# A change to a kernel

A Trainium2 kernel in Tile. Each change is traced through the code before it is run; then its result is given, and at the end why.

## The inputs

From the reference program:

~~~python
kernel_name = 'mk_gnn_preln_d1_gnn_r8_c1a144'
def setup_inputs(seed: int=0):
    np.random.seed(seed)
    _w = jnp.asarray
    def _rec_inputs():
        import jax
        import jax.numpy as jnp
        _gk = jax.random.key(seed)
        x = -0.0005121 + 1.001 * jax.random.normal(jax.random.fold_in(_gk, 1), (12500, 64), jnp.float32)
        _s = jax.random.randint(jax.random.fold_in(_gk, 2), (200000,), 0, 12500, jnp.int32)
        _d = jax.random.randint(jax.random.fold_in(_gk, 3), (200000,), 0, 12500, jnp.int32)
        _loop = jnp.arange(12500, dtype=jnp.int32)
        src = jnp.concatenate([_s, _d, _loop])
        dst = jnp.concatenate([_d, _s, _loop])
        _o = jnp.argsort(dst, stable=True)
        src = src[_o]
        dst = dst[_o]
        edge_attr_32 = -9.77346e-05 + 0.999888 * jax.random.normal(jax.random.fold_in(_gk, 12), (412500, 32), jnp.float32)
        return (x, src, dst, edge_attr_32)
    x, src, dst, edge_attr_32 = _rec_inputs()
    def _L0_gnn_setup():
        import jax, jax.numpy as jnp
        import numpy as np
        N_NODES = 6250
        N_EDGES = 200000
        NODE_DIM = 64
        EDGE_DIM = 32
        UNITS = 64
        def _glorot(key, shape):
            fan_in, fan_out = (shape[0], shape[1])
            lim = jnp.sqrt(6.0 / (fan_in + fan_out))
            return jax.random.uniform(key, shape, jnp.float32, -lim, lim)
        key = jax.random.key(seed)
        ks = jax.random.split(key, 16)
        msg_in = 2 * NODE_DIM + EDGE_DIM
        upd_in = NODE_DIM + UNITS
        return {'node_features': jax.random.normal(ks[0], (N_NODES, NODE_DIM), jnp.float32), 'edge_features': jax.random.normal(ks[1], (N_EDGES, EDGE_DIM), jnp.float32), 'senders': jax.random.randint(ks[2], (N_EDGES,), 0, N_NODES, jnp.int32), 'receivers': jnp.sort(jax.random.randint(ks[3], (N_EDGES,), 0, N_NODES, jnp.int32)), 'W1': _glorot(ks[4], (msg_in, UNITS)), 'b1': jnp.zeros((UNITS,), jnp.float32), 'W2': _glorot(ks[5], (UNITS, UNITS)), 'b2': jnp.zeros((UNITS,), jnp.float32), 'Wa1': _glorot(ks[6], (msg_in, UNITS)), 'ba1': jnp.zeros((UNITS,), jnp.float32), 'Wa2': _glorot(ks[7], (UNITS, 1)), 'ba2': jnp.zeros((1,), jnp.float32), 'Wu1': _glorot(ks[8], (upd_in, UNITS)), 'bu1': jnp.zeros((UNITS,), jnp.float32), 'Wu2': _glorot(ks[9], (UNITS, UNITS)), 'bu2': jnp.zeros((UNITS,), jnp.float32)}
    _L0_gnn_all = _L0_gnn_setup()
    _L0_gnn_in = {k: v for k, v in _L0_gnn_all.items() if k in ('W1', 'b1', 'W2', 'b2', 'Wa1', 'ba1', 'Wa2', 'ba2', 'Wu1', 'bu1', 'Wu2', 'bu2')}
    del _L0_gnn_all
    return {'x': x, 'src': src, 'dst': dst, 'edge_attr_32': edge_attr_32, 'L0_gnn_W1': _L0_gnn_in['W1'], 'L0_gnn_b1': _L0_gnn_in['b1'], 'L0_gnn_W2': _L0_gnn_in['W2'], 'L0_gnn_b2': _L0_gnn_in['b2'], 'L0_gnn_Wa1': _L0_gnn_in['Wa1'], 'L0_gnn_ba1': _L0_gnn_in['ba1'], 'L0_gnn_Wa2': _L0_gnn_in['Wa2'], 'L0_gnn_ba2': _L0_gnn_in['ba2'], 'L0_gnn_Wu1': _L0_gnn_in['Wu1'], 'L0_gnn_bu1': _L0_gnn_in['bu1'], 'L0_gnn_Wu2': _L0_gnn_in['Wu2'], 'L0_gnn_bu2': _L0_gnn_in['bu2']}
~~~

## The kernel

This version passes the check below. Parts that the changes do not touch are left out, as marked.

~~~python
from contextlib import ExitStack
import concourse.bass as bass
import concourse.tile as tile
from concourse import bass_isa, mybir
from concourse._compat import with_exitstack
from concourse.masks import make_identity
F32 = mybir.dt.float32
I32 = mybir.dt.int32
AF = mybir.ActivationFunctionType
ALU = mybir.AluOpType
AX = mybir.AxisListType
ENG = mybir.EngineType
PSUM = bass.MemoryType.PSUM
DRAM = bass.MemoryType.DRAM
P = 128
EP = 128
D = 64
DE = 32
U = 64
C = 2 * U
S1 = U + 1
K = 8
G = 16
R = 32
SHIFT = 8
W = R + SHIFT
WR = 64
H = K // 2
E2 = H * EP
B = 4
# ... lines 31 to 41 stand in the diff
BIG = 3.0e38
UNSET = 1.0e30
PARTS = [("pair", 4 * C), ("we", C), ("bias", C), ("wu2h", 2 * D), ("wa2", U), ("bu2", D), ("w2b", U), ("wu1a", U), ("wu2", D), ("ba2", 1), ("w_bup", 2 * U), ("bu1", 1)]
# ... lines 45 to 51 stand in the diff
    T = src.shape[1]
    NG = T // K
    NP = NB * P
    CB = 14 if NB % 14 == 0 else 2
    full = n_edges // EP
    const = ctx.enter_context(tc.tile_pool(name="const", bufs=1))
# ... lines 58 to 64 stand in the diff
    xb_d = dram.tile([NT, P, NC * D], F32, name="xb_d")
    ident = const.tile([P, P], F32, name="ident")
    make_identity(nc, ident)
    w_all = const.tile([P, sum(n for _, n in PARTS)], F32, name="w_all")
    part, at = {}, 0
    for name, n in PARTS:
        part[name] = w_all[:, at:at + n]
        at += n
    nh = sum(n for _, n in PARTS[:HALVED])
    w_pair = part["pair"].rearrange("p (r n) -> p r n", r=2)
# ... lines 75 to 79 left out
    src_full = const.tile([P, T], I32, name="src_sb")
    src_sb = src_full[:EP]
    base_sb = const.tile([1, NG + 1], I32, name="base_sb")
    iota_w = const.tile([P, 2, W], F32, name="iota_w")
    nc.gpsimd.iota(iota_w, pattern=[[-SHIFT, 2], [1, W]], base=0, channel_multiplier=0,
# ... lines 85 to 91 left out
    nc.gpsimd.affine_select(real, real, pattern=[[-EP, K]], compare_op=ALU.is_ge, fill=0.0,
                            base=n_edges - 1 - (NG - 1) * K * EP, channel_multiplier=-1)
    unreal = const.tile([EP, K], F32, name="unreal")
    nc.vector.tensor_scalar(unreal, real, 1.0, BIG, op0=ALU.subtract, op1=ALU.mult)
    zero = const.tile([P, P], F32, name="zero")
    nc.vector.memset(zero, 0.0)
    dloc = const.tile([EP, T], F32, name="dloc")
    bj = const.tile([P, NG, 2], F32, name="bj")
    hS = const.tile([2 * D, NP + 2 * W], F32, name="hS")
# ... lines 101 to 107 stand in the diff
        x_v = x.rearrange("(p b) d -> p b d", b=NB)
        sizes = [8] + [min(CB, NB - 16 - c) for c in range(0, NB - 16, CB)] + [8] if NB > 16 else [NB]
        chunks = [(sum(sizes[:i]), n) for i, n in enumerate(sizes)]
        xcs = []
        room = hS.shape[1] - NP // 2
        for i, (c, n) in enumerate(chunks):
            at = NP // 2 + i * CB * D
            if (i + 1) * CB * D <= room:
                xc = hS[:, at:at + n * D].rearrange("p (b d) -> p b d", d=D)
            else:
                xc = node.tile([P, CB, D], F32, name="xc", bufs=1)[:, :n, :]
# ... lines 119 to 123 left out
        nc.sync.dma_start(src_full, src)
        nc.sync.dma_start(base_sb[:, :NG], first)
        dst_full = node1.tile([P, T], I32, name="dst_sb")
        nc.sync.dma_start(dst_full, dst)
        dst_sb = dst_full[:EP]
        base_full = node1.tile([P, NG], I32, name="base_p")
        base_p = base_full[:EP]
        nc.sync.dma_start(base_full, bass.AP(tensor=first.tensor, offset=first.offset,
                                             ap=[[0, P], [1, NG]]))
        pin = tc.keep_in_program_order
        def windows():
            pin(nc.vector.tensor_tensor(dloc.rearrange("p (g k) -> p g k", k=K),
                                        dst_sb.rearrange("p (g k) -> p g k", k=K),
                                        base_p[:, :, None].to_broadcast([EP, NG, K]), ALU.subtract))
            last4 = dloc.rearrange("p (g k) -> p g k", k=K)[:, :, H:]
            pin(nc.vector.tensor_scalar(last4, last4, -float(SHIFT), None, op0=ALU.add))
            pin(nc.vector.tensor_tensor(dloc[:, T - K:], dloc[:, T - K:], real, ALU.mult))
            for h in range(2):
                pin(nc.vector.tensor_scalar(bj[:, :, h], base_full, iota_p, float(SHIFT * h),
                                            op0=ALU.add, op1=ALU.add))
            fall = node1.tile([EP, NG - 1], F32, name="fall")
            pin(nc.vector.tensor_tensor(fall, base_p[:, :NG - 1], base_p[:, 1:], ALU.subtract))
# ... lines 146 to 148 left out
        pin(nc.scalar.activation(node1.tile([P, 1], F32, name="spare"), eps, AF.Sqrt))
        xms, sqs, rstds, hs, tss = ({} for _ in range(5))
        def squares(i):
            subtract(i)
            square(i)
        def subtract(i):
            n = chunks[i][1]
            total = node.tile([P, CB], F32, name="total")[:, :n]
            pin(nc.vector.tensor_reduce(total, xcs[i], AX.X, ALU.add))
            xm = xms[i] = node.tile([P, CB, D], F32, name="xm", bufs=3)[:, :n, :]
            pin(nc.vector.scalar_tensor_tensor(xm, total[:, :, None].to_broadcast([P, n, D]), -1.0 / D,
                                               xcs[i], op0=ALU.mult, op1=ALU.add))
        def square(i):
            n = chunks[i][1]
            sq = sqs[i] = node.tile([P, CB, D], F32, name="sq", bufs=3)[:, :n, :]
            pin(nc.scalar.activation(sq, xms[i], AF.Square))
        def totals(i):
            n = chunks[i][1]
            rstd = rstds[i] = node.tile([P, CB], F32, name="rstd")[:, :n]
            pin(nc.vector.tensor_reduce(rstd, sqs.pop(i), AX.X, ALU.add))
        def deviation(i):
            pin(nc.scalar.activation(rstds[i], rstds[i], AF.Sqrt, bias=eps, scale=1.0 / D))
        def normal(i):
            n = chunks[i][1]
            rstd = rstds.pop(i)
            pin(nc.vector.reciprocal(rstd, rstd))
            h = hs[i] = node.tile([P, CB, D], F32, name="h")[:, :n, :]
            pin(nc.vector.scalar_tensor_tensor(h, xms.pop(i), 0.0,
                                               rstd[:, :, None].to_broadcast([P, n, D]),
                                               op0=ALU.max, op1=ALU.mult))
        def transpose(i):
            c, nn = chunks[i]
            h = hs.pop(i)
            pts = []
            for b in range(0, nn, 8):
# ... lines 184 to 188 left out
                pin(nc.scalar.copy(hT[:, q:q + n // 2, :], pt[:, :n // 2, :]))
        def senders(i, first, last):
            c, nn = chunks[i]
            last = min(last, nn)
            if first == 0:
                tss[i] = node.tile([P, CB, C], F32, name="ts")[:, :nn, :]
            ts = tss[i]
            for b in range(first, last, 4):
                m = min(4, last - b)
                pn = node_ps.tile([P, 4, C], F32, name="pn", bufs=4)
                for k in range(0, m, 2):
                    pin(nc.tensor.matmul(pn[:, k:k + 2, :], hT[:, (c + b + k) // 2, :],
                                         w_pair[:, 0], start=True, stop=True))
                pin(nc.scalar.copy(ts[:, b:b + m, :], pn[:, :m, :]))
            if last == nn:
                pin(nc.sync.dma_start(
                    ts_d.rearrange("(p b) f -> p b f", b=NB)[:, c:c + nn, :], tss.pop(i)))
# ... lines 206 to 209 left out
        pin(nc.vector.tensor_scalar(w_all[:, :nh], w_all[:, :nh], 0.5, None, op0=ALU.mult))
        for i in range(nch + 1):
# ... lines 212 to 219 left out
            if i + 2 < nch:
                subtract(i + 2)
# ... lines 222 to 228 left out
        for c, nn in chunks:
            tr = node.tile([P, CB, C], F32, name="tr")[:, :nn, :]
            for b in range(0, nn, 4):
                n = min(4, nn - b)
                pn = node_ps.tile([P, 4, C], F32, name="pn", bufs=4)
                for i in range(0, n, 2):
                    pin(nc.tensor.matmul(pn[:, i:i + 2, :], hT[:, (c + b + i) // 2, :],
                                         w_pair[:, 1], start=True, stop=True))
                pin(nc.vector.tensor_tensor(tr[:, b:b + n, :], pn[:, :n, :],
                                            bias[:, None, :].to_broadcast([P, n, C]), ALU.add))
            pin(nc.scalar.dma_start(
                tr_d[:NP, :].rearrange("(p b) f -> p b f", b=NB)[:, c:c + nn, :], tr))
        pin(nc.scalar.dma_start(tr_d[NP:, :], zero[:WR, :]))
    one_pass(tc, n_edges, locals())
    again = nc.values_load(wrong[0:1, 0:1], min_val=0, max_val=1,
                           skip_runtime_bounds_check_because="it is the outcome of a comparison")
    with tc.If(again > 0, label="again"):
        general(tc, n_edges, locals(), dst[:EP])
def tile_bias(tc, c, first, v, work, ps, bus):
    nc = tc.nc
    pin = tc.keep_in_program_order
    m = min(NC, v["NB"] - c)
    if first:
        bus[c] = work.tile([U, P * NC], F32, name="bu", bufs=1)[:, :P * m]
    elif m <= 4:
        return
    i = 0 if first else 4
# ... lines 256 to 258 left out
    to = bus[c].rearrange("u (h k p b) -> u k h p b", h=2, k=2, b=m // 2)
    for b in range(i, i + n):
# ... lines 261 to 265 left out
        at = b - k * (m // 2)
        pin(nc.vector.tensor_scalar(
            to[:, k, :, :, at:at + 2 * q - 1:2],
            pb[rows, (b - i) // 2:(b - i) // 2 + q, :].rearrange("u q (h p) -> u h p q", h=2),
            v["bu1"][rows], None, op0=ALU.add))
def tile_bias_out(tc, c, v, bus):
    m = min(NC, v["NB"] - c)
# ... lines 273 to 275 left out
def halves(ap, c, n, k, NB):
    return ap.rearrange("(h p b) d -> p h b d", h=2, b=NB)[:, :, c + k * n // 2:c + (k + 1) * n // 2, :]
def tile_rest(tc, c, step, v, work, rest):
    nc = tc.nc
    n = min(NC, v["NB"] - c)
    if step == 0:
        xt = rest[c] = work.tile([P, 4 * P], F32, name="xt", bufs=1)[:, :n * D]
        for k in range(2):
            nc.sync.dma_start(
                xt[k * P // 2:(k + 1) * P // 2].rearrange("p (h b d) -> p h b d", h=2, d=D),
                halves(v["x"], c, n, k, v["NB"]))
    elif step == 1:
        xv = rest[c].rearrange("p (b d) -> p b d", d=D)
        tc.keep_in_program_order(
            nc.vector.tensor_tensor(xv, xv, v["bu2_r"][:, None, :].to_broadcast([P, n, D]), ALU.add))
    else:
        nc.sync.dma_start(v["xb_d"][c // NC, :, :n * D], rest.pop(c))
def one_pass(tc, n_edges, v):
    nc = tc.nc
    NB, T, NG, NP, NT = (v[k] for k in ("NB", "T", "NG", "NP", "NT"))
    ident, iota_w, bj, dloc, src_full, base_sb, real, unreal, far, wrong = (
        v[k] for k in ("ident", "iota_w", "bj", "dloc", "src_full", "base_sb", "real", "unreal",
                       "far", "wrong"))
    ts_d, tr_d, bq_d, xb_d, edge, dst_row = (
        v[k] for k in ("ts_d", "tr_d", "bq_d", "xb_d", "edge", "dst_row"))
    wa2, ba2_c, w2b, wu1a, wu2h, we, gather = (
        v[k] for k in ("wa2", "ba2_c", "w2b", "wu1a", "wu2h", "we", "gather"))
    ACTS, WINS, AHEAD = 8, 3, 2
    starts = list(range(0, NG - 11, B)) + [NG - 11, NG - 9] + list(range(NG - 7, NG))
# ... lines 305 to 307 left out
    pin = tc.keep_in_program_order
    with ExitStack() as ctx:
        keep = ctx.enter_context(tc.tile_pool(name="keep", bufs=1))
        NH = NP // 2
        sums = keep.tile([P, NH + 2 * W], F32, name="sums")
        stand = v["hS"][D:, NH:]
        bases = keep.tile([33, NG + 1], I32, name="bases")
# ... lines 315 to 317 left out
        nc.vector.tensor_scalar(base_lo[:, :NG], base_sb[:, :NG], float(NH), float(W),
                                op0=ALU.min, op1=ALU.add)
        nc.vector.tensor_scalar(base_hi[:, :NG], base_sb[:, :NG], float(W - NH), 0.0,
                                op0=ALU.add, op1=ALU.max)
        nmax = keep.tile([P, NS + 1], F32, name="nmax")
        nc.vector.memset(nmax[:, 0:1], BIG)
        scale = keep.tile([P, NS], F32, name="scale")
        total = keep.tile([P, 1], F32, name="total")
        nc.vector.memset(total, 0.0)
        start = keep.tile([P, 2], F32, name="start")
        nc.vector.memset(start[:, 0:1], 0.0)
        nc.vector.memset(start[:, 1:2], UNSET)
        ones = keep.tile([P, P], F32, name="ones")
        nc.vector.memset(ones, 1.0)
        inv = keep.tile([P, 1], F32, name="inv")
# ... lines 333 to 339 stand in the diff
            nc.vector.memset(pick[D + R * h:D + R * h + 1, h * U:(h + 1) * U], 1.0)
        w2u = keep.tile([S1, 2, U], F32, name="w2u")
        acts = [keep.tile([EP, K, S1], F32, name=f"acts{i}") for i in range(ACTS)]
        for a in acts:
            nc.vector.memset(a[:, :, U:S1], 1.0)
        wins = [keep.tile([P, 2, 2, C], F32, name=f"wins{i}") for i in range(WINS)]
        for w in wins:
            nc.vector.memset(w, 0.0)
            for r in range(2):
                rows = slice(WR + r * DE, WR + (r + 1) * DE)
                nc.vector.tensor_copy(w[rows, :, r, :], we[rows, None, :].to_broadcast([DE, 2, C]))
        with tc.tile_pool(name="work2", bufs=2) as work2, \
# ... lines 352 to 358 stand in the diff
            nc.vector.tensor_copy(w2t, w2t_ps)
            w2u_ps = one_ps.tile([P, 4, P], F32, name="mt")[:S1, 0, :U]
# ... lines 361 to 409 stand in the diff
            def registers(g, engine, at, base=base_sb, top=NP - 1):
                n = min(NQ, NG + (base is not base_sb) - g)
                _, regs = nc.values_load_multi_w_load_instructions(
                    base[0:1, g:g + n], engines=[engine], min_val=0, max_val=top,
                    skip_runtime_bounds_check_because=WHY)
                for i in range(n):
                    at[g + i] = regs[i]
            def load(g):
                t = g * K
                if g % NQ == 0:
# ... lines 420 to 426 stand in the diff
                        in_offset=bass.IndirectOffsetOnAxis(ap=src_full[:rows, t + j:t + j + 1], axis=0))
                if g % NQ == 0:
                    n = min(NQ, NG - g) * E2
                    eo = eos[g // NQ % 2]
                    i = g // NQ % 2
                    db = dbs[i * WR:(i + 1) * WR].bitcast(I32)
                    for i in range(g, min(g + NQ, NG)):
                        e = slice((i - g) * E2, (i - g + 1) * E2)
                        ees[i] = eo[:, e], db[:, e]
                    nc.sync.dma_start(eo[WR:, :n],
                                      edge[:, g * E2:g * E2 + n])
                    for r in range(2):
                        nc.sync.dma_start(
                            db[r * R:(r + 1) * R, :n],
                            bass.AP(tensor=dst_row.tensor, offset=dst_row[r:r + 1, g * E2:].offset,
                                    ap=[[0, R], [1, n]]))
                eo, db = ees.pop(g)
                win = wins[g % WINS]
                for r in range(2):
                    nc.sync.dma_start(win[r * R:(r + 1) * R, :, r, :],
                                      tr_w[bass.ds(at_sp[g], R), :, :])
                for h in range(2):
                    e = slice(h * E2 // 2, (h + 1) * E2 // 2)
                    pin(nc.vector.tensor_scalar(eo[:WR, e], db[:, e], bj[g // NQ % 2 * WR:(g // NQ % 2 + 1) * WR, g, h:h + 1], None,
                                                op0=ALU.is_equal))
# ... lines 452 to 472 stand in the diff
                if g < NG - 1:
                    message()
                att = th[:, :, 0:U]
                pin(nc.vector.scalar_tensor_tensor(att, th[:, :, 0:U], 1.0, gs[:, :, 0:U],
                                                   op0=ALU.add, op1=ALU.mult))
                pin(nc.vector.tensor_tensor(att, att, wa2[:EP, None, :].to_broadcast([EP, K, U]),
                                            ALU.mult))
                k = (g - starts[s]) * K
                pin(nc.vector.tensor_reduce(lgs[s][:, k:k + K], att, AX.X, ALU.add))
                if then:
                    then()
                if g == starts[s] + size[s] - 1:
                    mts[s] = top(s)
                if g == NG - 1:
                    message()
            def top(s):
                n = size[s] * K
                lg = lgs[s]
                pin(nc.vector.tensor_tensor(lg[:, :n], lg[:, :n], ba2_c[:EP].to_broadcast([EP, n]), ALU.add))
                if s == NS - 1:
                    pin(nc.vector.tensor_tensor(lg[:, n - K:n], lg[:, n - K:n], real, ALU.mult))
                    pin(nc.vector.tensor_tensor(lg[:, n - K:n], lg[:, n - K:n], unreal, ALU.add))
                mx = small.tile([EP, 1], F32, name="mx")
                pin(nc.vector.tensor_reduce(mx, lg[:, :n], AX.X, ALU.max))
                mt = one_ps.tile([P, 4, P], F32, name="mt")[:, 0, :EP]
                pin(nc.tensor.transpose(mt, mx.to_broadcast([EP, P]), ident[:EP, :EP]))
                return mt
            def weigh(s):
                n = size[s] * K
                gm = small.tile([P, 1], F32, name="gm")
                pin(nc.vector.tensor_reduce(gm, mts.pop(s), AX.X, ALU.max, negate=True))
                pin(nc.vector.tensor_tensor(nmax[:, s + 1:s + 2], gm, nmax[:, s:s + 1], ALU.min))
                fall = small.tile([P, 1], F32, name="fall")
                pin(nc.vector.tensor_tensor(fall, nmax[:, s + 1:s + 2], nmax[:, s:s + 1], ALU.subtract))
                pin(nc.scalar.activation(scale[:, s:s + 1], fall, AF.Exp))
                p = ps_[s] = small.tile([EP, B * K], F32, name="p")
                psum = small.tile([EP, 1], F32, name="psum")
                pin(nc.scalar.activation(p[:, :n], lgs.pop(s)[:, :n], AF.Exp, bias=nmax[:EP, s + 1:s + 2],
                                         accum_out=psum))
                psums[s] = psum
            def by_node(g):
# ... lines 514 to 524 stand in the diff
                                         start=j == 0, stop=j == K - 1))
# ... lines 526 to 532 stand in the diff
                                     start=True, stop=True))
            def put(g, part=None):
                if g % NQ == 0 and g not in at_lo:
                    registers(g, ENG.DVE, at_lo, base_lo, NH + W)
                    registers(g, ENG.DVE, at_hi, base_hi, NH + W)
                s = batch[g]
                for h, at in enumerate((at_lo, at_hi)):
                    rows, cells = slice(h * U, (h + 1) * U), bass.ds(at[g], W)
                    if part != "stand":
                        pp = pps[g]
                        if g == starts[s]:
                            pin(nc.vector.scalar_tensor_tensor(sums[rows, cells], sums[rows, cells],
                                                               scale[rows, s:s + 1], pp[rows],
                                                               op0=ALU.mult, op1=ALU.add))
                        else:
                            pin(nc.vector.tensor_tensor(sums[rows, cells], sums[rows, cells], pp[rows],
                                                        ALU.add))
                    if part != "sums":
                        pin(nc.vector.tensor_copy(stand[h * R:(h + 1) * R, cells],
                                                  nmax[h * R:(h + 1) * R, s + 1:s + 2].to_broadcast([R, W])))
            assert NB % 2 == 0 and NT <= 13
            bs, xs, spare = {}, {}, {}
            def width(t):
                return min(NC, NB - t * NC)
            def inputs(t):
                n = P // 2 * NC
                if t < 8:
                    i = (t // 4 + (NG - 1) // NQ + 1) % 2
                    bs[t], xs[t] = eos[i][:, t % 4 * n:(t % 4 + 1) * n], hS[:, t * n:(t + 1) * n]
                else:
                    gs = gather.tile([P, K, C], F32, name="gs").rearrange("p k c -> p (k c)")
                    bs[t], xs[t] = gs[:, :n], gs[:, n:]
# ... lines 565 to 573 left out
            def totals(s):
                pin(nc.vector.scalar_tensor_tensor(total[:EP], total[:EP], scale[:EP, s:s + 1], psums.pop(s),
                                                   op0=ALU.mult, op1=ALU.add))
            def sum_up(g):
# ... lines 578 to 582 left out
                    put(two)
                yield
                if one is not None:
                    project(one)
                if g is not None:
                    s = batch[g]
                    weigh_upto(s)
                    if g == starts[s]:
                        totals(s)
# ... lines 592 to 598 stand in the diff
            for g in range(NG):
                more = None
                if done <= g - B - 1 or g >= NG - 14 and done < g - 3 or g >= NG - 8 and done < g - 2 or \
                        g >= NG - 6 and done < g - 1 or g >= NG - 4 and done < g:
                    more, done = sum_up(done), done + 1
                if more and g == NG - 1:
                    next(more)
                begin(g)
                if more and g < NG - 1:
                    next(more)
                if g < 4:
                    w = -(-(NH + 2 * W) // 4)
                    for k, table in enumerate((sums, stand)):
                        piece = table[:, g * w:min((g + 1) * w, NH + 2 * W)]
# ... lines 613 to 625 stand in the diff
                    next(more)
# ... lines 627 to 633 stand in the diff
                    for _ in sum_up(done):
                        pass
                    done += 1
                    if g == starts[batch[g]] + size[batch[g]] - 1:
                        weigh_upto(batch[g])
                for t in {NG - 5: [0, 1], NG - 4: [2, 3], NG - 2: range(4, NT)}.get(g, []):
                    inputs(t)
                if g == min(30, NG):
                    pin(nc.vector.tensor_reduce(far[:, 0:1], dloc, AX.X, ALU.max))
                    pin(nc.vector.tensor_scalar(far[:, 0:1], far[:, 0:1], -float(R - 1), None,
                                                op0=ALU.add))
                if g == min(40, NG):
                    pin(nc.vector.tensor_reduce(far[:, 1:2], dloc, AX.X, ALU.min, negate=True))
                if g == min(46, NG):
                    worst = small.tile([EP, 1], F32, name="worst", bufs=1)
                    pin(nc.vector.tensor_reduce(worst, far, AX.X, ALU.max))
                    worst_ps = one_ps.tile([P, 4, P], F32, name="mt")[:EP, 0, :EP]
                    pin(nc.tensor.transpose(worst_ps, worst.to_broadcast([EP, EP]), ident[:EP, :EP]))
# ... lines 652 to 654 left out
                if g >= 16 and g // 8 - 2 < NT:
# ... lines 656 to 658 left out
                    elif g % 8 in (0, 3, 6):
                        tile_rest(tc, c, g % 8 // 3, v, work2, rest)
            tc.mark_branch_hint_location("again", "LikelyTaken",
                                         engines=[ENG.SP, ENG.DVE, ENG.PE, ENG.Activation])
            two, one = at[1], at[0]
            end(NG - 1, then=lambda: put(two))
            out_of(one)
            weigh_upto(NS - 1)
            totals(NS - 1)
            project(one)
            by_node(NG - 1)
            put(one, "stand")
            put(NG - 1, "stand")
            put(one, "sums")
            last = nmax[:, NS:NS + 1]
            free = [gather.tile([P, K, C], F32, name="gs").rearrange("p k c -> p (k c)") for _ in range(2)]
            free.append(hS[:, 8 * P // 2 * NC:8 * P // 2 * NC + K * C])
            uts, outs = ([f[:, i * P // 2 * NC:(i + 1) * P // 2 * NC] for f in free] for i in range(2))
            free_ps = [pre_ps.tile([P, K, C], F32, name="pe").rearrange("p k c -> p (k c)") for _ in range(3)]
            acts_ps = [free_ps[0]]
            sv, fv = (t[:, W:W + NH].rearrange("f (p b) -> f p b", b=NB) for t in (sums, stand))
            facs, ths, pos = {}, {}, {}
            def factor(t):
                n = width(t)
                if t in (1, 2):
                    acts_ps.append(one_ps.tile([P, 4, P], F32, name=(None, "sp", "mt")[t]).rearrange("p k c -> p (k c)"))
                fac = facs[t] = acts_ps[t % 3][:, :P // 2 * n]
                pin(nc.tensor.matmul(fac.rearrange("u (p b) -> u p b", b=n), pick[D:],
                                     fv[:, :, t * NC:t * NC + n], start=True, stop=True))
                pin(nc.scalar.activation(fac, fac, AF.Exp, bias=last, scale=-1.0))
            def first(t):
                n = width(t)
                fac, ut = facs.pop(t), uts[t % 3][:, :P // 2 * n]
                for k in range(2):
                    pin(nc.vector.scalar_tensor_tensor(
# ... lines 694 to 696 left out
                        op0=ALU.mult, op1=ALU.mult))
                pin(nc.gpsimd.tensor_tensor(ut, ut, bs.pop(t), ALU.add))
            def silu(t):
                n = P // 2 * width(t)
                ut, th = uts[t % 3][:, :n], acts_ps[t % 3][:, :n]
                pin(nc.scalar.activation(th, ut, AF.Tanh, scale=0.5))
                pin(nc.vector.scalar_tensor_tensor(ut, th, 1.0, ut, op0=ALU.add, op1=ALU.mult))
            def second(t):
                n = width(t) // 2
                uv = uts[t % 3][:, :P * n].rearrange("u (m i) -> u i m", i=n)
                po = pos[t] = free_ps[1 + t % 2][:, :H * 2 * D].rearrange("p (i h d) -> p i h d", h=2, d=D)[:, :n]
                for i in range(n):
                    pin(nc.tensor.matmul(po[:, i, :, :], uv[:, i], wu2h, start=True, stop=True))
            def rest(t):
                n = width(t)
                res = outs[t % 3][:, :n * D]
                rv, xv = (a.rearrange("p (h i d) -> p i h d", h=2, d=D) for a in (res, xs.pop(t)))
                pin(nc.vector.tensor_tensor(rv, pos.pop(t), xv, ALU.add))
                for k in range(2):
                    nc.sync.dma_start(
                        halves(v["out"], t * NC, n, k, NB),
# ... lines 718 to 725 left out
            for t in range(NT + 2):
                if t < NT:
                    first(t)
# ... lines 729 to 737 left out
def general(tc, n_edges, v, dst):
    nc = tc.nc
    NB, T, NG, NP, CB, full = (v[k] for k in ("NB", "T", "NG", "NP", "CB", "full"))
    ident, src_sb, ts_d, tr_d, edge, dram = (
        v[k] for k in ("ident", "src_sb", "ts_d", "tr_d", "edge", "dram"))
    wa2, ba2_c, bu2_r, w2b, wu1a, wu2, bu_d, w_edge = (
        v[k] for k in ("wa2", "ba2_c", "bu2_r", "w2b", "wu1a", "wu2", "bu_d", "we"))
    with ExitStack() as ctx:
        keep = ctx.enter_context(tc.tile_pool(name="keep_g", bufs=1))
        act_d = dram.tile([EP, T, S1], F32, name="act_d")
        sum_d = [dram.tile([NP + P, S1], F32, name=f"sum_d{r}") for r in range(TABLES)]
        before = keep.tile([EP, EP], F32, name="before")
        nc.vector.memset(before, 1.0)
        nc.gpsimd.affine_select(before, before, pattern=[[-1, EP]], compare_op=ALU.is_gt, fill=0.0,
                                base=0, channel_multiplier=1)
        spare = keep.tile([EP, 1], F32, name="spare")
        nc.gpsimd.iota(spare, pattern=[[0, 1]], base=NP, channel_multiplier=1,
                       allow_small_or_imprecise_dtypes=True)
        dst_sb = v["hS"][:EP, :T].bitcast(I32)
        nc.sync.dma_start(dst_sb, dst)
# ... lines 758 to 762 left out
        rows = (NP + P) // P
# ... lines 764 to 768 left out
        with tc.tile_pool(name="bu_g", bufs=2) as work:
            for t in range(v["NT"]):
                m = min(NC, NB - t * NC)
# ... lines 772 to 775 left out
                for h in range(2):
                    for k in range(2):
                        nc.scalar.copy(
# ... lines 779 to 782 left out
        with tc.tile_pool(name="gather_g", bufs=2) as gather, \
                tc.tile_pool(name="edge_g", bufs=2) as work, \
                tc.tile_pool(name="edge_g_ps", bufs=2, space=PSUM) as edge_ps:
            for g in range(0, T, G):
                ng = min(G, T - g)
                et = work.tile([DE, 2, G // 2 * EP], F32, name="et")
                for r in range(2):
                    nc.sync.dma_start(et[:, r, :ng // 2 * EP],
                                      edge[r * DE:(r + 1) * DE, g // 2 * EP:(g + ng) // 2 * EP])
                act = work.tile([EP, G, S1], F32, name="act")
                nc.vector.memset(act[:, :, U:S1], 1.0)
                for k in range(0, ng, K):
                    gs = gather.tile([EP, K, C], F32, name="gs_g")
                    gd = gather.tile([EP, K, C], F32, name="gd_g")
                    for j in range(K):
                        t = g + k + j
                        for to, table, idx in ((gs, ts_d, src_sb), (gd, tr_d, dst_sb)):
                            nc.gpsimd.indirect_dma_start(
                                out=to[:, j, :], out_offset=None, in_=table[:, :],
                                in_offset=bass.IndirectOffsetOnAxis(ap=idx[:, t:t + 1], axis=0))
                    pe = edge_ps.tile([P, K, C], F32, name="pe_g")[:EP]
# ... lines 804 to 807 left out
                    nc.vector.tensor_tensor(gs, gs, gd, ALU.add)
                    nc.vector.tensor_tensor(gs, pe, gs, ALU.add)
                    nc.scalar.activation(act[:, k:k + K, 0:U], gs[:, :, U:C], AF.Silu, scale=2.0)
                    att = work.tile([EP, K, U], F32, name="att_g")
                    nc.scalar.activation(att, gs[:, :, 0:U], AF.Silu, scale=2.0)
                    nc.vector.tensor_tensor(att, att, wa2[:EP, None, :].to_broadcast([EP, K, U]), ALU.mult)
                    nc.vector.tensor_reduce(logit[:, g + k:g + k + K], att, AX.X, ALU.add)
                nc.sync.dma_start(act_d[:, g:g + ng, :], act[:, :ng, :])
        nc.vector.tensor_scalar(logit, logit, ba2_c[:EP], None, op0=ALU.add)
        if full < T:
            nc.gpsimd.affine_select(logit[:, full:], logit[:, full:], pattern=[[-EP, T - full]],
                                    compare_op=ALU.is_ge, fill=NEG, base=n_edges - 1 - full * EP,
# ... lines 820 to 825 left out
        nc.vector.tensor_scalar(top_all, top_all, -1.0, None, op0=ALU.mult)
# ... lines 827 to 829 left out
        nc.vector.tensor_reduce(total[:EP], logit, AX.X, ALU.add)
        inv = keep.tile([P, 1], F32, name="inv_g")
        nc.gpsimd.partition_all_reduce(inv, total, P, bass_isa.ReduceOp.add)
        nc.vector.reciprocal(inv, inv)
        with tc.tile_pool(name="sums_g", bufs=2) as work, \
                tc.tile_pool(name="sums_g_ps", bufs=2, space=PSUM) as sums_ps:
            for g in range(0, T, G):
# ... lines 837 to 839 left out
                for k in range(0, ng, K):
# ... lines 841 to 843 left out
                    for j in range(K):
                        nc.tensor.transpose(row[:, j, :], dstf[:, t + j:t + j + 1].to_broadcast([EP, EP]),
                                            ident[:EP, :EP])
                    same = work.tile([EP, K, EP], F32, name="same")
                    nc.vector.tensor_tensor(same, row, mine[:, :, None].to_broadcast([EP, K, EP]), ALU.is_equal)
                    weight = work.tile([EP, K, EP], F32, name="weight")
                    nc.vector.tensor_tensor(weight, same,
                                            logit[:, t:t + K, None].to_broadcast([EP, K, EP]), ALU.mult)
                    nc.vector.tensor_tensor(same, same, before[:, None, :].to_broadcast([EP, K, EP]), ALU.mult)
# ... lines 853 to 855 left out
                    nc.vector.tensor_scalar(away, mine, -1.0, spare, op0=ALU.mult, op1=ALU.add)
                    nc.vector.tensor_tensor(away, away, later, ALU.mult)
                    to = work.tile([EP, K], I32, name="to")
                    nc.vector.tensor_tensor(to, away, mine, ALU.add)
# ... lines 860 to 863 left out
                    sm = work.tile([EP, K, S1], F32, name="sm")
                    nc.scalar.copy(sm, ps[:, :, :S1])
                    for j in range(K):
                        nc.gpsimd.indirect_dma_start(
                            out=sum_d[(t + j) % TABLES][:, :],
                            out_offset=bass.IndirectOffsetOnAxis(ap=to[:, j:j + 1], axis=0),
                            in_=sm[:, j, :], in_offset=None, compute_op=ALU.add)
        x_v = v["x"].rearrange("(p b) d -> p b d", b=NB)
        out_v = v["out"].rearrange("(p b) d -> p b d", b=NB)
        sum_v = [s[:NP, :].rearrange("(p b) f -> p b f", b=NB) for s in sum_d]
        with tc.tile_pool(name="upd_g", bufs=2) as work, \
                tc.tile_pool(name="upd_g_ps", bufs=2, space=PSUM) as upd_ps:
            for c in range(0, NB, CB):
# ... lines 877 to 879 left out
                for r in range(1, TABLES):
                    nc.vector.tensor_tensor(part[:, 0], part[:, 0], part[:, r], ALU.add)
# ... lines 882 to 884 left out
                for b in range(0, CB, 4):
# ... lines 886 to 894 left out
                    nc.vector.tensor_scalar(aT[:, :n, :], pg[:, :n, :], inv[:U], None, op0=ALU.mult)
# ... lines 896 to 900 left out
                    nc.vector.tensor_tensor(uT[:, :n, :], pu[:, :n, :], bb[:, :n, :], ALU.add)
# ... lines 902 to 905 left out
                    nc.vector.tensor_tensor(res[:, b:b + n, :], po[:, :n, :],
                                            bu2_r[:, None, :].to_broadcast([P, n, D]), ALU.add)
                nc.vector.tensor_tensor(res, res, xc, ALU.add)
                nc.sync.dma_start(out_v[:, c:c + CB, :], res)
_WEIGHTS = ["W1", "b1", "W2", "b2", "Wa1", "ba1", "Wa2", "ba2", "Wu1", "bu1", "Wu2", "bu2"]
def _laid_out(w):
    import numpy as np
    first = np.concatenate([w["Wa1"], w["W1"]], axis=1)
    part = {k: np.zeros((P, n), np.float32) for k, n in PARTS}
    for r in range(2):
        for h in range(2):
            at = (2 * r + h) * C
            part["pair"][h * D:(h + 1) * D, at:at + C] = first[r * D:(r + 1) * D]
    for r in (0, 64, 96):
        part["we"][r:r + DE] = first[2 * D:]
# ... lines 921 to 932 left out
    return np.concatenate([part[k] for k, _ in PARTS], axis=1)
def kernel(x, src, dst, edge_attr_32, **weights):
    import numpy as np
    import concourse.bacc as bacc
    from concourse.bass_utils import run_bass_kernel_spmd
    x, src, dst, edge = (np.asarray(a) for a in (x, src, dst, edge_attr_32))
    n, e = x.shape[0], src.shape[0]
    nb = -(-n // P)
    t = -(-e // (EP * K)) * K
    def padded(a, rows, mode="constant"):
        return np.pad(a, [(0, rows - a.shape[0])] + [(0, 0)] * (a.ndim - 1), mode=mode)
    dst_row = padded(dst, t * EP, "edge")
# ... lines 945 to 951 stand in the diff
        "edge": np.ascontiguousarray(
            padded(edge, t * EP).reshape(t // 2, 2, EP, DE).transpose(1, 3, 0, 2).reshape(2 * DE, -1)),
    }
    arrays["weights"] = _laid_out({w: np.asarray(weights[f"L0_gnn_{w}"]) for w in _WEIGHTS})
    arrays = {f"in_{k}_dram": v for k, v in arrays.items()}
    nc = bacc.Bacc("TRN2", target_bir_lowering=False, num_devices=1)
    args = [nc.dram_tensor(k, v.shape, mybir.dt.from_np(v.dtype), kind="ExternalInput").ap()
            for k, v in arrays.items()]
    out = nc.dram_tensor("out_0_dram", (nb * P, D), F32, kind="ExternalOutput").ap()
    with tile.TileContext(nc) as tc:
        gnn_kernel(tc, e, *args, out)
    r = run_bass_kernel_spmd(nc, [arrays], core_ids=[0])
    return r.results[0]["out_0_dram"][:n]
~~~

## The check

Each version is built for the chip and then run in the instruction-level simulator with its race detector on. The run must end, and the outputs must be finite and agree with the reference within bounds. A version can fail by a data race, a semaphore race, a deadlock, NaN or inf, wrong values, a read of memory that it has not written, or a refusal by the build. The simulator fills memory that was never written with NaN and refuses most reads of bytes that still belong to an earlier tile. Tile gives a tile its slot at its first write; tiles of one tag take their slots in the order in which the code first writes them, while other ready work may be reordered; a deadlock over slots is found when the kernel is built.

## Change 1, to the kernel above

~~~diff
--- before.py
+++ after.py
@@ -31,11 +31,6 @@
 NQ = 4
 NC = 8
 TABLES = 4
-EVERY = 5
-LEADS = {0: 9, 3: 10}
-SLOTS = ((0, 28), (28, 24), (52, 28), (80, 24), (104, 24))
-FIRST = 10
-ROUND = 12582912.0
 WIDE = 128
 EPS = 1e-5
 NEG = -3.0e38
@@ -45,7 +40,7 @@
 HALVED = 4
 WHY = "a receiver's number; windows past the last node are padded"
 @with_exitstack
-def gnn_kernel(ctx: ExitStack, tc: tile.TileContext, n_edges, x, src, src_row, dst, dst_row, first, edge,
+def gnn_kernel(ctx: ExitStack, tc: tile.TileContext, n_edges, x, src, dst, dst_row, first, edge,
                weights, out):
     nc = tc.nc
     NB = x.shape[0] // P
@@ -58,7 +53,6 @@
     dram = ctx.enter_context(tc.tile_pool(name="dram", bufs=1, space=DRAM))
     ts_d = dram.tile([NP, C], F32, name="ts_d")
     tr_d = dram.tile([NP + WR, C], F32, name="tr_d")
-    list_d = dram.tile([len(LEADS), P, EP], I32, name="list_d")
     bu_d = dram.tile([U, NB, P], F32, name="bu_d")
     NT = -(-NB // NC)
     bq_d = dram.tile([NT, P, P // 2 * NC], F32, name="bq_d")
@@ -101,7 +95,7 @@
     hT = hS[:, :NP // 2].rearrange("d (b p) -> d b p", p=P)
     far = const.tile([EP, 3], F32, name="far")
     wrong = const.tile([EP, 1], I32, name="wrong")
-    gather = ctx.enter_context(tc.tile_pool(name="gather", bufs=7))
+    gather = ctx.enter_context(tc.tile_pool(name="gather", bufs=6))
     with tc.tile_pool(name="node1", bufs=1) as node1, \
             tc.tile_pool(name="node", bufs=2) as node, \
             tc.tile_pool(name="node_ps", bufs=2, space=PSUM) as node_ps:
@@ -333,7 +327,6 @@
         eos = [keep.tile([P, NQ * H * P], F32, name=f"eo{i}") for i in range(2)]
         dbs = keep.tile([P, NQ * H * P], F32, name="dbs")
         hS = v["hS"]
-        w_s = v["w_pair"][:D, 0, :C]
         pick = keep.tile([P, P], F32, name="pick")
         nc.vector.memset(pick, 0.0)
         for h in range(2):
@@ -352,7 +345,7 @@
                 tc.tile_pool(name="small", bufs=3) as small, \
                 tc.tile_pool(name="pre_ps", bufs=AHEAD + 1, space=PSUM) as pre_ps, \
                 tc.tile_pool(name="one_ps", bufs=1, space=PSUM) as one_ps:
-            pes, gss, lgs, ps_, psums, sps, pps, ees, mts, lists, cols = ({} for _ in range(11))
+            pes, gss, lgs, ps_, psums, sps, pps, ees, mts, sms = ({} for _ in range(10))
             w2t_ps = one_ps.tile([P, 4, P], F32, name="mt")[:U, 0, :S1]
             nc.tensor.transpose(w2t_ps, w2b, ident[:S1, :S1])
             w2t = small.tile([U, S1], F32, name="w2t", bufs=1)
@@ -361,49 +354,6 @@
             nc.tensor.matmul(w2u_ps, w2t, wu1a, start=True, stop=True)
             for h in range(2):
                 nc.vector.tensor_copy(w2u[:, h, :], w2u_ps)
-            chosen = [g for g in range(FIRST, NG - 12) if g % EVERY in LEADS]
-            of_phase = {r: [g for g in chosen if g % EVERY == r] for r in LEADS}
-            def column_lists():
-                m = NB // 2
-                for i, (r, gs) in enumerate(of_phase.items()):
-                    n, e = len(gs), (gs[0] * K + K - 1) * EP
-                    num = small.tile([P, EP], I32, name="num", bufs=2)[:n]
-                    nc.sync.dma_start(num, bass.AP(tensor=v["src_row"].tensor,
-                                                   offset=v["src_row"][:, e:].offset,
-                                                   ap=[[EVERY * K * EP, n], [1, EP]]))
-                    to = small.tile([P, EP], I32, name="to", bufs=1)[:n]
-                    near = small.tile([P, EP], F32, name="near", bufs=1)[:n]
-                    column = small.tile([P, EP], I32, name="column", bufs=2)[:n]
-                    pin(nc.vector.tensor_scalar(to, num, 1, None, op0=ALU.logical_shift_right))
-                    pin(nc.vector.tensor_scalar(near, to, 1.0 / m, 0.5 / m - 0.5, op0=ALU.mult, op1=ALU.add))
-                    pin(nc.vector.tensor_scalar(near, near, ROUND, None, op0=ALU.add))
-                    pin(nc.vector.tensor_scalar(near, near, ROUND, float(1 - m * P),
-                                                op0=ALU.subtract, op1=ALU.mult))
-                    pin(nc.vector.scalar_tensor_tensor(near, to, float(P), near, op0=ALU.mult, op1=ALU.add))
-                    pin(nc.vector.tensor_scalar(num, num, 1, None, op0=ALU.bitwise_and))
-                    pin(nc.vector.scalar_tensor_tensor(column, num, float(NH), near, op0=ALU.mult, op1=ALU.add))
-                    nc.sync.dma_start(v["list_d"][i, :n, :], column)
-            def upper(k, n):
-                w = -(-NH // n)
-                a, b = k * w, min((k + 1) * w, NH)
-                nc.sync.dma_start(hS[:D, NH + a:NH + b], hS[D:, a:b])
-            def listed(g):
-                if g in chosen:
-                    to = lists[g] = small.tile([1, EP], I32, name="listed", bufs=3)
-                    nc.sync.dma_start(to, v["list_d"][list(LEADS).index(g % EVERY),
-                                                      (g - of_phase[g % EVERY][0]) // EVERY][None, :])
-            def columns(g, first, n):
-                if first == 0:
-                    cols[g] = small.tile([D, EP], F32, name="cols", bufs=2)
-                _, regs = nc.values_load_multi_w_load_instructions(
-                    lists[g][0:1, first:first + n], engines=[ENG.Activation], min_val=0, max_val=NP - 1,
-                    skip_runtime_bounds_check_because=WHY)
-                for i in range(n):
-                    pin(nc.scalar.copy(cols[g][:, first + i:first + i + 1], hS[:D, bass.ds(regs[i], 1)]))
-            def burst(g, k):
-                for c in range(g, g + 7):
-                    if c in chosen and 0 <= 2 * g + k - (2 * c - LEADS[c % EVERY]) < len(SLOTS):
-                        columns(c, *SLOTS[2 * g + k - (2 * c - LEADS[c % EVERY])])
             at_sp, at_lo, at_hi, bus, rest = {}, {}, {}, {}, {}
             tr_w = bass.AP(tensor=tr_d.tensor, offset=tr_d.offset,
                            ap=[[C, NP + WR - SHIFT], [SHIFT * C, 2], [1, C]])
@@ -420,7 +370,7 @@
                     registers(g, ENG.SP, at_sp)
                 full = gather.tile([P, K, C], F32, name="gs")
                 gs = gss[g] = full[:EP]
-                for j in range(K - (g in chosen)):
+                for j in range(K):
                     rows = WIDE if j == 3 else EP
                     nc.gpsimd.indirect_dma_start(
                         out=full[:rows, j, :], out_offset=None, in_=ts_d[:, :],
@@ -452,21 +402,16 @@
                 pe = pes[g] = pre_ps.tile([P, K, C], F32, name="pe")[:EP]
                 for q in range(H):
                     pin(nc.tensor.matmul(pe[:, 2 * q:2 * q + 2, :], eo[:, q * EP:(q + 1) * EP],
-                                         win[:, q // 2, :, :], start=True,
-                                         stop=q < H - 1 or g not in chosen))
-                if g in chosen:
-                    pin(nc.tensor.matmul(pe[:, K - 1, :], cols.pop(g), w_s, start=False, stop=True))
+                                         win[:, q // 2, :, :], start=True, stop=True))
             def begin(g):
-                n = K - (g in chosen)
-                pin(nc.vector.tensor_tensor(gss[g][:, :n, :], pes[g][:, :n, :], gss[g][:, :n, :], ALU.add))
-                if n < K:
-                    pin(nc.vector.tensor_copy(gss[g][:, n, :], pes[g][:, n, :]))
-                pin(nc.scalar.activation(pes[g], gss[g], AF.Tanh))
+                sm = sms[g] = work2.tile([EP, K, C], F32, name="sm", bufs=3)
+                pin(nc.vector.tensor_tensor(sm, pes[g], gss.pop(g), ALU.add))
+                pin(nc.scalar.activation(pes[g], sm, AF.Tanh))
             def end(g, then=None):
                 s = batch[g]
                 if g == starts[s]:
                     lgs[s] = small.tile([EP, B * K], F32, name="lg")
-                gs, th = gss.pop(g), pes.pop(g)
+                gs, th = sms.pop(g), pes.pop(g)
                 def message():
                     pin(nc.vector.scalar_tensor_tensor(acts[g % ACTS][:, :, 0:U], th[:, :, U:C], 1.0,
                                                        gs[:, :, U:C], op0=ALU.add, op1=ALU.mult))
@@ -514,11 +459,11 @@
                 k = (g - starts[batch[g]]) * K
                 wt = work2.tile([EP, K, W], F32, name="wt")
                 p = ps_[batch[g]]
-                for j in range(K):
-                    pin(nc.vector.tensor_scalar(wt[:, j, :], iota_w[:EP, j // H, :],
-                                                dloc[:, g * K + j:g * K + j + 1],
-                                                p[:, k + j:k + j + 1],
-                                                op0=ALU.is_equal, op1=ALU.mult))
+                places = dloc[:, g * K:(g + 1) * K].rearrange("p (h j) -> p h j", h=2)
+                pin(nc.vector.tensor_tensor(wt.rearrange("p (h j) w -> p h j w", h=2),
+                                            iota_w[:EP, :, None, :].to_broadcast([EP, 2, H, W]),
+                                            places[:, :, :, None].to_broadcast([EP, 2, H, W]), ALU.is_equal))
+                pin(nc.vector.tensor_tensor(wt, wt, p[:, k:k + K, None].to_broadcast([EP, K, W]), ALU.mult))
                 sp = sps[g] = one_ps.tile([P, 4, P], F32, name="sp")[:S1, 0, :W]
                 for j in range(K):
                     pin(nc.tensor.matmul(sp, acts[g % ACTS][:, j, :], wt[:, j, :],
@@ -526,7 +471,7 @@
             def out_of(g):
                 sp = sps[g]
                 ss = sps[g] = work2.tile([S1, W], F32, name="ss")
-                pin(nc.scalar.copy(ss, sp))
+                pin(nc.vector.tensor_copy(ss, sp))
             def project(g):
                 pp = pps[g] = one_ps.tile([P, 4, P], F32, name="mt")[:, 0, :W]
                 pin(nc.tensor.matmul(pp, w2u.rearrange("s h u -> s (h u)"), sps.pop(g),
@@ -592,7 +537,6 @@
                     by_node(g)
                 at[:] = g, one
                 yield
-            column_lists()
             for g in range(AHEAD):
                 load(g)
             done = 0
@@ -613,13 +557,10 @@
                         n = piece.shape[0]
                         pin(nc.scalar.activation(
                             piece, start[:n, k:k + 1].to_broadcast([n, piece.shape[1]]), AF.Copy))
-                    upper(g, 4)
                 if more:
                     next(more)
-                burst(g, 0)
                 if g + AHEAD < NG:
                     load(g + AHEAD)
-                listed(g + 7)
                 if g >= 16 and g // 8 - 2 < NT and g % 8 in (1, 5):
                     tile_bias(tc, (g // 8 - 2) * NC, g % 8 == 1, v, work2, one_ps, bus)
                 if more:
@@ -627,7 +568,6 @@
                 if g == NG - 1:
                     break
                 end(g)
-                burst(g, 1)
                 if batch[g] and g == starts[batch[g]]:
                     weigh_upto(batch[g] - 1)
                 if g in (NG - 15, NG - 9, NG - 7, NG - 5):
@@ -945,7 +885,6 @@
     arrays = {
         "x": padded(x, nb * P),
         "src": padded(np.ascontiguousarray(padded(src, t * EP).reshape(t, EP).T), P),
-        "src_row": padded(src, t * EP)[None, :],
         "dst": padded(np.ascontiguousarray(dst_row.reshape(t, EP).T), P),
         "dst_row": np.ascontiguousarray(dst_row.reshape(t // 2, 2, EP).transpose(1, 0, 2).reshape(2, -1)),
         "first": np.ascontiguousarray(dst_row[None, ::EP * K]),
~~~

### Trace

**Step 1. Hunks in order.**
- Constants `EVERY`, `LEADS`, `SLOTS`, `FIRST`, `ROUND` go.
- `gnn_kernel` loses `src_row`; the last hunk drops it from `arrays`.
- `list_d` (DRAM) goes.
- Pool `gather`: `bufs=7` becomes `bufs=6`; its tag is `gs`.
- `w_s` goes; the dictionaries `lists`, `cols` become `sms`.
- `column_lists`, `upper`, `listed`, `columns`, `burst` and their calls go, with the small tags `num`, `to`, `near`, `column`, `listed`, `cols`.
- `load` gathers all `K` columns and drops the extra matmul on `pe[:, K - 1, :]`.
- `begin` writes a new tile `sm` (work2, three slots, `[128, 8, 128]`) instead of `gs` in place; `end` reads `sms`.
- `by_node` builds `wt` by two tensor operations.
- `out_of` copies `sp` on VectorE rather than ScalarE.

**Step 2. Arguments.** The signature is now `x, src, dst, dst_row, first, edge, weights, out`. `arrays` lists x, src, dst, dst_row, first, edge, then `weights`. The call is positional, and the orders agree. No printed line still uses `src_row`, `list_d`, `w_s`, `chosen` or `upper`.

**Step 3. Gathers and matmul flags.** Does column 7 get written for every g? `for j in range(K)` now issues eight gathers, so yes. With the extra matmul gone, `stop=True` on each of the four q matmuls is right: each writes 256 columns, starts its own group, and nothing accumulates afterwards. q=0 and q=1 share a bank, and q=1's start clears bits but not data, as the Trainium skill's PSUM page states. The data of q=0 stands.

**Step 4. `begin` and `end`.** `sm = pes + gss.pop(g)` has one PSUM input, `pes[g]`, and one SBUF input, which is legal on VectorE. Tanh reads `sm` and writes `pes[g]`; `end` pops `sms[g]` and uses `gs[:, :, U:C]` and `gs[:, :, 0:U]`, the same values as before. `end(g)` runs before `begin(g+1)`, so three slots suffice. At g = 402 the loop breaks before `end`, and `end(NG - 1, ...)` follows; the entry is still there.

**Step 5. `by_node`.** `places` is `[128, 2, 4]`, and column h*4+j matches the old `j // H`. Compare `iota_w[:, h, w]` with `places[h, j]`, then multiply by `p[:, k+j]`: the same mask and weight. Both operands start at partition 0. `wt` is `[128, 8, 40]`, split as h=2, j=4. Values agree.

**Step 6. `out_of`.** VectorE may read PSUM; `sp` and `ss` are fp32, `[65, 40]`. The order after `by_node`'s matmuls and before `project` follows from tile dependencies. No fault here.

**Step 7. Space.** n = 12500 gives NB = 98, NP = 12544, NH = 6272; e = 412500 gives T = 3224, NG = 403, NS = 98 + 2 + 7 = 107. Rounded to 32 B:
- const: about 88096 (`hS` 50496, `src_full` and `dloc` 12896 each, `w_all` 5408, `bj` 3232, others).
- gather: 6 × 4096 = 24576.
- keep: about 76928 (`sums` 25408, `acts` 16640, `eos` 16384, `dbs` 8192, `wins` 6144, others).
- work2: `wt` 2560, `ss` 320, `bu` 4096, `xt` 2048, `sm` 12288: 21312.
- small: about 1472.

The sum is about 212384 against about 212,800 (224 KiB less 16 KiB scratch). About 450 bytes remain, with some small tiles possibly in left-out lines. It fits on what is printed, narrowly. PSUM is unchanged: `pre_ps` 3 × 2 banks plus `sp` and `mt` make 8.

**Step 8. Do six `gs` slots serve the main loop?** At g, `load(g + 2)` takes a tile while g's was freed by `begin(g)`'s add. Live tiles are g+1 and g+2, so the steady state needs about three. First trips: loads 0 and 1, then load 2 after `begin(0)`. Six is ample. At g = 400, `load(402)` takes the last loop tile; `begin(402)` frees it.

**Step 9. Do six serve the tail?** The tag has other users. `inputs(t)` takes for t ≥ 8 `gs = gather.tile([P, K, C], F32, name="gs")`, with `bs[t], xs[t] = gs[:, :n], gs[:, n:]`, n = 64 × 8 = 512. NT = ceil(98 / 8) = 13. At g = NG - 2 = 401 the loop calls `inputs` for `range(4, NT)`, so t = 8, 9, 10, 11, 12 take five tiles. They hold inputs that `first(t)` reads by `bs.pop(t)` and `rest(t)` by `xs.pop(t)`.

Then `free = [gather.tile(... name="gs") ... for _ in range(2)]` takes two more. The third entry of `free` lies in `hS`. The need is 5 + 2 = 7 live together, and the pool now has 6.

**Step 10. Could one of the five be released before the seventh is first written?** `free[0]` is first written through `uts[0]` in `first(0)`, taking the sixth slot once tile 402 is released. `free[1]` is first written through `uts[1]` in `first(1)`, whose printed lines write `ut = uts[t % 3]` by `pin(nc.vector.scalar_tensor_tensor(`. It needs a release of one of six:
- An input tile t = 8..12 is released only after `rest(t)` reads `xs.pop(t)`. That read is a pinned VectorE add, traced later than `first(1)` in `for t in range(NT + 2)`, and `first(8)` before it is pinned as well.
- `free[0]` carries `uts[0]` and `outs[0]`, which serve t = 0, 3, 6, 9, 12, so it is still in use at t = 12, also after `first(1)`.

So the pinned write in `first(1)` waits for a slot that only later pinned VectorE work can release. Can the five inputs be placed after `free[1]` instead? Tiles of one tag are first written in code order, and the inputs come first. The DMA lines in the left-out part of `inputs` cannot reduce the count, since all five tiles are consumed later.

**Step 11. Remaining places.** The seven slots of the earlier version were exactly this 5 + 2. Moving the sum into `sm` shortens a loop tile's life but does not touch this tail count.

**Step 12. Weighing.** Arithmetic, shapes and operands of the changed code close, and space closes narrowly. The tail's demand for seven `gs` tiles against six slots is certain on every schedule, because `first(1)` precedes every release. The build should find a slot cycle. A space refusal from unseen tiles is the lesser alternative. Forecast: deadlock.

Verdict before the run: it deadlocks (chance of passing: 5 in 100).

### Result

The version deadlocked.

~~~text
DeadlockException: Deadlock detected!
Tile gs_30201 (needed by I-30222, InstTensorScalarPtr from kernel.py::633) is waiting for a slot of tag 'gs' (without tag= or offset=, a tile's tag is its name) of pool 'gather' (bufs=6); all of that tag's slots are held by gs_30082, gs_30085, gs_30088, gs_30091, gs_30094, gs_30200.
If the tiles on a line above must be live at the same time, raise bufs= for their tag or give some of them another tag.
  line 900, in kernel: with tile.TileContext(nc) as tc:
~~~

## Trying a fix

Steps 9 and 10 found this. gs_30201 is `free[1]`, first written by I-30222 in `first(1)`; gs_30082 to gs_30094 are the five `inputs` tiles and gs_30200 is `free[0]`. The seventh tile needs another home: tag `sm` has the same shape and is idle after `end(NG - 1)`.

~~~diff
--- before.py
+++ after.py
@@ -405,5 +405,5 @@
                                          win[:, q // 2, :, :], start=True, stop=True))
             def begin(g):
-                sm = sms[g] = work2.tile([EP, K, C], F32, name="sm", bufs=3)
+                sm = sms[g] = work2.tile([EP, K, C], F32, name="sm", bufs=2)
                 pin(nc.vector.tensor_tensor(sm, pes[g], gss.pop(g), ALU.add))
                 pin(nc.scalar.activation(pes[g], sm, AF.Tanh))
@@ -612,5 +612,6 @@
             put(one, "sums")
             last = nmax[:, NS:NS + 1]
-            free = [gather.tile([P, K, C], F32, name="gs").rearrange("p k c -> p (k c)") for _ in range(2)]
+            free = [gather.tile([P, K, C], F32, name="gs").rearrange("p k c -> p (k c)"),
+                    work2.tile([P, K, C], F32, name="sm", bufs=2).rearrange("p k c -> p (k c)")]
             free.append(hS[:, 8 * P // 2 * NC:8 * P // 2 * NC + K * C])
             uts, outs = ([f[:, i * P // 2 * NC:(i + 1) * P // 2 * NC] for f in free] for i in range(2))
~~~

The tail now needs 5 + 1 = 6 `gs` tiles, which six slots hold, and `free[1]` takes an `sm` slot released by the earlier `end` calls. Two `sm` slots suffice, since `end(g)` comes before `begin(g + 1)`. `work2` falls by 4096 bytes per partition, so total SBUF use is 1536 below the version that passed, whatever the left-out tiles take. A numeric fault hidden by the deadlock is the remaining, small risk. Chance of passing: 92 in 100.

The patched version passed the check.

The pass confirms that five `inputs` tiles and one `free` tile fit six `gs` slots, that two `sm` slots serve the loop and `free[1]`, and that operands and values hold in the simulator; the patched version was not run on a chip. The patch cures the fault for the check. It gives up the third `sm` slot, so `begin(g + 1)` has one spare slot. The `bufs=2` hunk was not tested alone and is not proven necessary.

## Why change 1 failed

Once all slots of a tag are held, Tile hands out another only after the last use of a tile that holds one. So a pinned first write that comes before pinned uses, on the same engine, of all the tag's held tiles can never start; for tiles that must be live together the build's message asks to raise `bufs=` or to give some of them another tag. Before the change, `bufs=7` in the `gather` pool protected these lines: it was exactly the tail's five plus two, although the loop itself needed fewer.

On a chip. The build stops while the instructions are being ordered, so no program exists and nothing reaches a chip.

The trace in hindsight. The forecast of a deadlock was right. Steps 9 and 10 decided it: five `inputs` tiles plus two `free` tiles against six slots, with `first(1)` ahead of every release.

Step 7's sum, "about 212384 against about 212,800", covers printed tiles only. The patched version uses 4096 bytes per partition less in `work2`, so its pass does not confirm that total with three `sm` slots. The pass does support the readings of operands and values in steps 3 to 6, which the patch leaves as they were. The DMA lines in `inputs` and part of `first` are left out, and step 10 names the former; its count needs neither.

To carry over. When a pool's `bufs=` is lowered, count every place that takes the same tag, including prefetches and scratch tiles after the loop. For each first write that comes when all the slots are held, find a release that can happen before it.
